# A change to a kernel

A Trainium2 kernel in Tile for eight cores. Each change is traced through the code before it is run; then its result is given, and at the end why.

## The inputs

From the reference program:

~~~python
kernel_name = 'mk_sandwich_d1_jaxref_r8_e9f66d'
~~~

The reference program's inputs, by name, type and shape, before any split over the cores:

~~~text
L0_attn_x: bfloat16 [1, 2048, 256]
L0_attn_wq_codes: bfloat16 [256, 2048]
L0_attn_wq_scales: bfloat16 [8, 2048]
L0_attn_bq: bfloat16 [2048]
L0_attn_wk_codes: bfloat16 [256, 2048]
L0_attn_wk_scales: bfloat16 [8, 2048]
L0_attn_bk: bfloat16 [2048]
L0_attn_wv_codes: bfloat16 [256, 2048]
L0_attn_wv_scales: bfloat16 [8, 2048]
L0_attn_bv: bfloat16 [2048]
L0_attn_wo_codes: bfloat16 [2048, 256]
L0_attn_wo_scales: bfloat16 [64, 256]
L0_attn_bo: bfloat16 [256]
L0_ffn_Wr: bfloat16 [256, 8]
L0_ffn_Wg: bfloat16 [8, 256, 176]
L0_ffn_Wu: bfloat16 [8, 256, 176]
L0_ffn_Wd: bfloat16 [8, 176, 256]
~~~

## The kernel

This version passes the check below.

~~~python
from contextlib import ExitStack
import numpy as np
import concourse.bass as bass
import concourse.tile as tile
from concourse import mybir
ACT = mybir.ActivationFunctionType
ALU = mybir.AluOpType
F32 = mybir.dt.float32
BF16 = mybir.dt.bfloat16
F16 = mybir.dt.float16
_ALL8 = ("core_a", "core_b", "hbm")
S, D, I, E = 2048, 256, 176, 8
NCH = 4
NT = S // 128
EI = E * I
NB = EI // 128
GROUPS = [list(range(8))]
SCALE = 1.0 / float(np.sqrt(128.0))
EPS = 1e-5
def input_shard_spec():
    return {
        "L0_attn_wq_codes": (None, _ALL8), "L0_attn_wq_scales": (None, _ALL8), "L0_attn_bq": (_ALL8,),
        "L0_attn_wk_codes": (None, _ALL8), "L0_attn_wk_scales": (None, _ALL8), "L0_attn_bk": (_ALL8,),
        "L0_attn_wv_codes": (None, _ALL8), "L0_attn_wv_scales": (None, _ALL8), "L0_attn_bv": (_ALL8,),
        "L0_attn_wo_codes": (_ALL8, None), "L0_attn_wo_scales": (_ALL8, None),
    }
def kernel(tc: tile.TileContext, ins: dict, outs: list) -> None:
    nc = tc.nc
    out = outs[0][0]
    g = {k[3:]: v for k, v in ins.items()}
    x = g["attn_x"][0]
    pid = nc.sync.partition_id()
    with ExitStack() as ctx:
        const = ctx.enter_context(tc.sbuf_pool(name="const", bufs=1))
        work = ctx.enter_context(tc.sbuf_pool(name="work", bufs=2))
        ppool = ctx.enter_context(tc.sbuf_pool(name="ppool", bufs=2))
        small = ctx.enter_context(tc.sbuf_pool(name="small", bufs=4))
        ps_s = ctx.enter_context(tc.psum_pool(name="ps_s", bufs=2))
        ps_o = ctx.enter_context(tc.psum_pool(name="ps_o", bufs=2))
        ps_m = ctx.enter_context(tc.psum_pool(name="ps_m", bufs=2))
        ctx.enter_context(tc.manual_schedule())
        x_sb = const.tile([128, NT, D], BF16, name="x_sb")
        xv = x.rearrange("(c p j) d -> c p j d", c=NCH, j=4)
        for q in range(NCH):
            (nc.sync if q % 2 == 0 else nc.scalar).dma_start(out=x_sb[:, 4 * q:4 * q + 4, :], in_=xv[q])
        ident = const.tile([128, 128], F16, name="ident")
        nc.gpsimd.memset(ident[:], 0.0)
        nc.gpsimd.affine_select(out=ident[:], in_=ident[:], compare_op=ALU.not_equal, fill=1.0, base=0,
                                pattern=[[-1, 128]], channel_multiplier=1)
        W = {}
        def load_w(n, dq):
            codes = const.tile([128, 2, 256], BF16, name=f"{n}_codes_sb")
            scl = const.tile([128, 2, 256], BF16, name=f"{n}_scl_sb")
            dq.dma_start(out=codes[:], in_=g[f"attn_{n}_codes"].rearrange("(k p) f -> p k f", p=128))
            sc = g[f"attn_{n}_scales"].rearrange("(k b) f -> b k f", b=4)
            for b in range(4):
                dq.dma_start(out=scl[32 * b:32 * b + 32, :, :], in_=sc[b:b + 1].broadcast_to([32, 2, 256]))
            W[n] = (const.tile([128, 2, 256], BF16, name=f"{n}_sb"), codes, scl)
        def dequant(n, eng):
            w, codes, scl = W[n]
            eng.tensor_tensor(w[:], codes[:], scl[:], ALU.mult)
            W[n] = w
        bias = {}
        def load_b(n, dq):
            t = const.tile([128, 2], BF16, name=f"{n}_raw")
            dq.dma_start(out=t[:], in_=g[f"attn_{n}"].rearrange("(h p) -> p h", p=128))
            bias[n] = (const.tile([128, 2], F32, name=f"{n}_f"), t)
        load_w("wk", nc.sync)
        load_w("wq", nc.scalar)
        load_b("bk", nc.sync)
        load_b("bq", nc.sync)
        load_w("wv", nc.sync)
        load_w("wo", nc.sync)
        load_b("bv", nc.sync)
        bo_sb = const.tile([128, D], BF16, name="bo_sb")
        nc.sync.dma_start(out=bo_sb[:], in_=g["attn_bo"].rearrange("(o d) -> o d", o=1).broadcast_to([128, D]))
        x_own = const.tile([64, NCH, D], BF16, name="x_own")
        xo = x[bass.ds(pid * 64, 2048 - 64 * 7), :]
        nc.sync.dma_start(out=x_own[:], in_=bass.AP(tensor=xo.tensor, offset=xo.offset, ap=[[D, 64], [512 * D, NCH], [1, D]]) if False else
                          x.rearrange("(c r m) d -> r m c d", c=NCH, r=8)[bass.ds(pid, 1)][0])
        wr = const.tile([128, 2, E], BF16, name="wr")
        nc.sync.dma_start(out=wr[:], in_=g["ffn_Wr"].rearrange("(k p) e -> p k e", p=128))
        wg = const.tile([128, 2, EI], BF16, name="wg")
        wu = const.tile([128, 2, EI], BF16, name="wu")
        for t, n in ((wg, "ffn_Wg"), (wu, "ffn_Wu")):
            for k in range(2):
                nc.sync.dma_start(out=t[:, k, :].rearrange("p (e i) -> p e i", e=E),
                                  in_=g[n][:, 128 * k:128 * k + 128, :].rearrange("e p i -> p e i"))
        wd = const.tile([128, NB, D], BF16, name="wd")
        nc.sync.dma_start(out=wd[:], in_=g["ffn_Wd"].rearrange("e i d -> (e i) d").rearrange("(b p) d -> p b d", p=128))
        sel_np = np.zeros((128, 67), np.float16)
        for p in range(128):
            sel_np[p, 4 * (p % 16) + 3] = 1.0
        sel = const.tile([128, 67], F16, name="sel")
        nc.sync.dma_start(out=sel[:], in_=nc.inline_tensor(sel_np, name="sel_c")[:, :])
        esel_np = np.zeros((E, EI), np.float16)
        for e in range(E):
            esel_np[e, e * I:(e + 1) * I] = 0.5
        esel = const.tile([E, EI], F16, name="esel")
        nc.sync.dma_start(out=esel[:], in_=nc.inline_tensor(esel_np, name="esel_c")[:, :])
        ones = const.tile([128, 128], F16, name="ones")
        nc.gpsimd.memset(ones[:], 1.0)
        mhalf = const.tile([128, 4], F32, name="mhalf")
        nc.gpsimd.memset(mhalf[:], -0.5)
        xnT = const.tile([128, 2, S], F16, name="xnT")
        qT = const.tile([128, 2, S], F16, name="qT")
        kT = const.tile([128, 2, S], F16, name="kT")
        v = const.tile([128, NT, 256], F16, name="v")
        xns = {}
        def ln1(q):
            st = small.tile([128, 4, 6], F32, name="st", tag="st")
            mv = small.tile([128, 4, 2], F32, name="mv", tag="mv")
            rs = small.tile([128, 4], F32, name="rs", tag="rs")
            for jj in range(4):
                nc.vector.bn_stats(st[:, jj, :], x_sb[:, 4 * q + jj, :])
            for jj in range(4):
                nc.vector.bn_aggr(mv[:, jj, :], st[:, jj, :])
            nc.vector.tensor_scalar(rs[:], mv[:, :, 1], EPS, None, ALU.add)
            nc.gpsimd.tensor_tensor(rs[:], rs[:], mhalf[:], ALU.pow)
            xn = work.tile([128, 4, D], F16, name="xn", tag="xn")
            xns[q] = xn
            return lambda: [nc.vector.tensor_scalar(xn[:, jj, :], x_sb[:, 4 * q + jj, :], mv[:, jj, 0:1], rs[:, jj:jj + 1], ALU.subtract, ALU.mult)
                            for jj in range(4)]
        def transp(q):
            xn = xns[q]
            tp = ps_m.tile([128, 2, 512], F16, name="tp", tag="m")
            for k in range(2):
                for jj in range(4):
                    nc.tensor.transpose(tp[:, k, 128 * jj:128 * jj + 128], xn[:, jj, 128 * k:128 * k + 128], ident[:])
            nc.scalar.copy(xnT[:, :, 512 * q:512 * q + 512], tp[:])
        def proj(dst, w, b, h, c, eng="v"):
            ps = ps_m.tile([128, 512], F32, name="pj", tag="m")
            for k in range(2):
                nc.tensor.matmul(ps[:], lhsT=W[w][:, k, 128 * h:128 * h + 128], rhs=xnT[:, k, 512 * c:512 * c + 512], start=k == 0, stop=k == 1)
            d = dst[:, h, 512 * c:512 * c + 512]
            if eng == "v":
                nc.vector.tensor_scalar(d, ps[:], bias[b][:, h:h + 1], None, ALU.add)
            else:
                nc.scalar.activation(d, ps[:], ACT.Identity, bias=bias[b][:, h:h + 1])
        def kproj(h, c, eng="v"):
            proj(kT, "wk", "bk", h, c, eng)
        def qproj(h, c, eng="v"):
            proj(qT, "wq", "bq", h, c, eng)
        def vproj(j2):
            ps = ps_m.tile([128, 2, 256], F32, name="pv", tag="m")
            for jj in range(2):
                for k in range(2):
                    j = 2 * j2 + jj
                    nc.tensor.matmul(ps[:, jj, :], lhsT=xnT[:, k, 128 * j:128 * j + 128], rhs=W["wv"][:, k, :], start=k == 0, stop=k == 1)
            nc.scalar.copy(v[:, 2 * j2:2 * j2 + 2, :], ps[:])
        bias_o = const.tile([128, D], F32, name="bias_o")
        def mk_bias_o():
            nc.gpsimd.tensor_copy(bias["bv"][0][:], bias["bv"][1][:])
            bvr = const.tile([128, 2, 128], BF16, name="bvr")
            for h in range(2):
                nc.vector.tensor_scalar(bvr[:, h, :], ones[:], bias["bv"][0][:, h:h + 1], None, ALU.mult)
            ps = ps_m.tile([128, 512], F32, name="bo", tag="m")
            for h in range(2):
                nc.tensor.matmul(ps[:, :D], lhsT=bvr[:, h, :], rhs=W["wo"][:, h, :], start=h == 0, stop=h == 1)
            nc.vector.scalar_tensor_tensor(bias_o[:], bo_sb[:], 0.125, ps[:, :D], ALU.mult, ALU.add)
        seg = {}
        def qk(step):
            s_i, gi = divmod(step, 8)
            c, h = divmod(s_i, 2)
            if gi == 0:
                seg[s_i] = dict(
                    P=ppool.tile([128, NT, 512], F16, name="P", tag="P"),
                    po=ps_o.tile([128, 512], F32, name="po", tag="o"),
                    acc=work.tile([128, 2, 512], F16, name="acc", tag="acc"),
                    accp=work.tile([128, 2, 512], F16, name="accp", tag="accp"))
            P = seg[s_i]["P"]
            s = ps_s.tile([128, 2, 512], F32, name="s", tag="s")
            for i in range(2):
                kb = 2 * gi + i
                nc.tensor.matmul(s[:, i, :], lhsT=kT[:, h, 128 * kb:128 * kb + 128], rhs=qT[:, h, 512 * c:512 * c + 512], start=True, stop=True)
            nc.scalar.activation(P[:, 2 * gi:2 * gi + 2, :], s[:], ACT.Exp, scale=SCALE)
        def pv(step):
            s_i, gi = divmod(step, 8)
            c, h = divmod(s_i, 2)
            sg = seg[s_i]
            P, po = sg["P"], sg["po"]
            for i in range(2):
                kb = 2 * gi + i
                nc.tensor.matmul(po[:], lhsT=v[:, kb, 128 * h:128 * h + 128], rhs=P[:, kb, :], start=kb == 0, stop=kb == NT - 1)
            pg = lambda a: P[:, 2 * a:2 * a + 2, :]
            acc, accp = sg["acc"], sg["accp"]
            if gi == 2:
                nc.gpsimd.tensor_tensor(accp[:], pg(1), pg(2), ALU.add)
            elif gi == 4:
                nc.gpsimd.tensor_tensor(accp[:], accp[:], pg(4), ALU.add)
            elif gi == 3:
                nc.vector.tensor_tensor(acc[:], pg(0), pg(3), ALU.add)
            elif gi in (5, 6, 7):
                nc.vector.tensor_tensor(acc[:], acc[:], pg(gi), ALU.add)
                if gi == 6:
                    nc.vector.tensor_tensor(acc[:], acc[:], accp[:], ALU.add)
        def finish_o(s_i, split=False):
            sg = seg[s_i]
            oT = sg["oT"] = work.tile([128, 512], F16, name="oT", tag=f"oT{s_i % 2}")
            if split:
                nc.scalar.mul(oT[:, :256], sg["po"][:, :256], 1.0 / 256.0)
                nc.vector.tensor_scalar(oT[:, 256:], sg["po"][:, 256:], 1.0 / 256.0, None, ALU.mult)
            else:
                nc.scalar.mul(oT[:], sg["po"][:], 1.0 / 256.0)
        def finish_l(s_i):
            sg = seg[s_i]
            acc = sg["acc"]
            lp = ps_m.tile([128, 512], F32, name="lp", tag="m")
            for t in range(4):
                for i in range(2):
                    nc.tensor.matmul(lp[:, t:t + 1], lhsT=acc[:, i, 128 * t:128 * t + 128], rhs=ones[:, 0:1], start=i == 0, stop=i == 1)
            l256 = small.tile([128, 4], F32, name="l256", tag="l256")
            r = sg["r"] = small.tile([128, 4], F32, name="r", tag="r")
            nc.vector.tensor_scalar(l256[:], lp[:, 0:4], 1.0 / 256.0, None, ALU.mult)
            nc.vector.reciprocal(r[:], l256[:])
        ch = [dict() for _ in range(NCH)]
        def outproj(c, h, t2):
            sg = seg[2 * c + h]
            if h == 0 and t2 == 0:
                ch[c]["t0"] = work.tile([128, 4, D], F32, name="t0", tag="t0")
                ch[c]["part"] = work.tile([128, 4, D], F16, name="part", tag="part")
            ps = ps_m.tile([128, 2, 256], F32, name="op", tag="m")
            for i in range(2):
                t = 2 * t2 + i
                nc.tensor.matmul(ps[:, i, :], lhsT=sg["oT"][:, 128 * t:128 * t + 128], rhs=W["wo"][:, h, :], start=True, stop=True)
            for i in range(2):
                t = 2 * t2 + i
                add = bias_o[:] if h == 0 else ch[c]["t0"][:, t, :]
                dst = ch[c]["t0"] if h == 0 else ch[c]["part"]
                nc.vector.scalar_tensor_tensor(dst[:, t, :], ps[:, i, :], sg["r"][:, t:t + 1], add, ALU.mult, ALU.add)
        def a2a(c):
            part = ch[c]["part"]
            recv = ch[c]["recv"] = work.tile([128, 4, D], F16, name="recv", tag="recv")
            with tc.collective(replica_groups=GROUPS, shared_outs=[recv[:]], sems=1) as cc:
                (rsem,) = cc.sems
                inc = cc.remote_dma_broadcast_einops(
                    recv[:].rearrange("p j d -> p (j d)"), part[:].rearrange("p j d -> p (j d)"),
                    remote_sem=rsem, rearrange="R (S p) f -> S (R p) f")
                cc.wait_inc(rsem, inc, acquire=[recv[:]])
        def post(c, tail=False):
            n = 64
            recv = ch[c]["recv"]
            pa = ps_m.tile([128, 512], F32, name="pa", tag="m")
            for jj in range(4):
                nc.tensor.matmul(pa[:n, :D], lhsT=sel[:, 3 - jj:3 - jj + n], rhs=recv[:, jj, :], start=jj == 0, stop=jj == 3)
            def stats(src):
                st = small.tile([64, 6], F32, name="st2", tag="st2")
                mv = small.tile([64, 2], F32, name="mv2", tag="mv2")
                rs = small.tile([64, 1], F32, name="rs2", tag="rs2")
                nc.vector.bn_stats(st[:], src)
                nc.vector.bn_aggr(mv[:], st[:])
                nc.vector.tensor_scalar(rs[:], mv[:, 1:2], EPS, None, ALU.add)
                nc.gpsimd.tensor_tensor(rs[:], rs[:], mhalf[:n, :1], ALU.pow)
                return mv, rs
            if not tail:
                pas = work.tile([64, D], F32, name="pas", tag="pas")
                nc.scalar.copy(pas[:], pa[:n, :D])
                pa = pas
            mv, rs = stats(pa[:n, :D])
            yield
            yield
            x1 = work.tile([64, D], F32, name="x1", tag="x1")
            nc.vector.tensor_scalar(x1[:], pa[:n, :D], mv[:, 0:1], rs[:], ALU.subtract, ALU.mult)
            nc.vector.tensor_tensor(x1[:], x1[:], x_own[:, c, :], ALU.add)
            mv, rs = stats(x1[:])
            yield
            yield
            xn2 = work.tile([64, D], F16, name="xn2", tag="xn2")
            nc.vector.tensor_scalar(xn2[:], x1[:], mv[:, 0:1], rs[:], ALU.subtract, ALU.mult)
            yield
            tp = ps_m.tile([128, 2, n], F16, name="tp2", tag="m")
            for k in range(2):
                nc.tensor.transpose(tp[:, k, :], xn2[:, 128 * k:128 * k + 128], ident[:n, :n])
            xT = work.tile([128, 2, n], F16, name="xT", tag="xT")
            nc.vector.tensor_copy(xT[:], tp[:])
            yield
            pr = ps_m.tile([128, 512], F32, name="pr", tag="m")
            for k in range(2):
                nc.tensor.matmul(pr[:n, :E], lhsT=xT[:, k, :], rhs=wr[:, k, :], start=k == 0, stop=k == 1)
            lg = small.tile([64, E], F32, name="lg", tag="lg")
            nc.vector.tensor_copy(lg[:], pr[:n, :E])
            m8 = small.tile([64, 8], F32, name="m8", tag="m8")
            nc.vector.max(m8[:], lg[:])
            nm = small.tile([64, 1], F32, name="nm", tag="nm")
            nc.vector.tensor_scalar(nm[:], m8[:, 0:1], -1.0, None, ALU.mult)
            ex = small.tile([64, E], F32, name="ex", tag="ex")
            nc.scalar.activation(ex[:], lg[:], ACT.Exp, bias=nm[:])
            nc.vector.memset(m8[:, 2:8], 3.0e38)
            rep = small.tile([64, E], F32, name="rep", tag="rep")
            nc.vector.match_replace(rep[:], m8[:], lg[:], -3.0e38)
            yield
            rounds = ((0, 6), (6, 11)) if tail else ((0, 4), (4, 8), (8, 11))
            h = work.tile([128, NB, n], BF16, name="h", tag="h")
            cT = small.tile([E, n], F16, name="cT", tag="cT")
            def combine():
                comb = small.tile([64, E], F32, name="comb", tag="comb")
                sm = small.tile([64, 1], F32, name="sm", tag="sm")
                nc.vector.scalar_tensor_tensor(comb[:], rep[:], -3.0e38, ex[:], ALU.is_le, ALU.mult, accum_out=sm[:])
                rc = small.tile([64, 1], F32, name="rc", tag="rc")
                nc.vector.reciprocal(rc[:], sm[:])
                cmb = small.tile([64, E], F16, name="cmb", tag="cmb")
                nc.vector.tensor_scalar(cmb[:], comb[:], rc[:], None, ALU.mult)
                return cmb
            def comb_t(cmb):
                tpc = ps_m.tile([128, n], F16, name="tpc", tag="m")
                nc.tensor.transpose(tpc[:E, :], cmb[:], ident[:n, :n])
                nc.vector.tensor_copy(cT[:], tpc[:E, :])
            def gate_up(b0, b1):
                nb = b1 - b0
                if tail:
                    gu = ps_s.tile([128, 2, 512], F32, name="gu", tag="s")
                else:
                    gu = ps_m.tile([128, 2, 256], F32, name="gu", tag="m")
                for i, w in ((0, wg), (1, wu)):
                    for b in range(b0, b1):
                        for k in range(2):
                            nc.tensor.matmul(gu[:, i, (b - b0) * n:(b - b0 + 1) * n], lhsT=w[:, k, 128 * b:128 * b + 128], rhs=xT[:, k, :], start=k == 0, stop=k == 1)
                th = work.tile([128, nb * n], BF16, name="th", tag=f"th{nb}")
                nc.scalar.activation(th[:], gu[:, 0, :nb * n], ACT.Tanh, scale=0.5)
                return gu, th
            def act_mul(b0, b1, gu, th):
                nb = b1 - b0
                t1 = work.tile([128, nb * n], F32, name="t1", tag=f"t1{nb}")
                nc.vector.scalar_tensor_tensor(t1[:], th[:], 1.0, gu[:, 0, :nb * n], ALU.add, ALU.mult)
                nc.vector.tensor_tensor(t1[:], t1[:], gu[:, 1, :nb * n], ALU.mult)
                return t1
            def scale(b0, b1, t1):
                nb = b1 - b0
                pc = ps_m.tile([128, 512], F32, name="pc", tag="m")
                for b in range(b0, b1):
                    nc.tensor.matmul(pc[:, (b - b0) * n:(b - b0 + 1) * n], lhsT=esel[:, 128 * b:128 * b + 128], rhs=cT[:], start=True, stop=True)
                nc.vector.tensor_tensor(h[:, b0:b1, :], t1[:].rearrange("p (b n) -> p b n", n=n), pc[:, :nb * n].rearrange("p (b n) -> p b n", n=n), ALU.mult)
            if tail:
                gts = [gate_up(b0, b1) for b0, b1 in rounds]
                cmb = combine()
                comb_t(cmb)
                t1s = [act_mul(*b, *gt) for b, gt in zip(rounds, gts)]
                for b, t1 in zip(rounds, t1s):
                    scale(*b, t1)
            else:
                cmb = combine()
                yield
                comb_t(cmb)
                yield
                for b in rounds:
                    gt = gate_up(*b)
                    yield
                    t1 = act_mul(*b, *gt)
                    scale(*b, t1)
                    yield
            py = ps_m.tile([128, 512], F32, name="py", tag="m")
            for b in range(NB):
                nc.tensor.matmul(py[:n, :D], lhsT=h[:, b, :], rhs=wd[:, b, :], start=b == 0, stop=b == NB - 1)
            if not tail:
                pys = work.tile([64, D], F32, name="pys", tag="pys")
                nc.scalar.copy(pys[:], py[:n, :D])
                py = pys
            mv, rs = stats(py[:n, :D])
            yield
            yield
            y = work.tile([64, D], F32, name="y", tag="y")
            nc.vector.tensor_scalar(y[:], py[:n, :D], mv[:, 0:1], rs[:], ALU.subtract, ALU.mult)
            ob = work.tile([64, D], BF16, name="ob", tag="ob")
            nc.vector.tensor_tensor(ob[:], y[:], x1[:], ALU.add)
            yield
            every = work.tile([64, 8, D], BF16, name="every", tag="every")
            with tc.collective(replica_groups=GROUPS, shared_outs=[every[:]], sems=1) as cc:
                (rsem,) = cc.sems
                inc = cc.remote_dma_broadcast_einops(every[:], ob[:], remote_sem=rsem, repeat="R p f -> S p R f")
                cc.wait_inc(rsem, inc, acquire=[every[:]])
            yield
            yield
            nc.sync.dma_start(out=out.rearrange("(c r m) d -> c m r d", c=NCH, r=8)[c], in_=every[:])
        ap0 = ln1(0)
        for n in ("bk", "bq"):
            nc.gpsimd.tensor_copy(bias[n][0][:], bias[n][1][:])
        bias["bk"], bias["bq"] = bias["bk"][0], bias["bq"][0]
        ap0()
        transp(0)
        dequant("wk", nc.vector)
        dequant("wq", nc.vector)
        kproj(0, 0)
        qproj(0, 0)
        dequant("wv", nc.gpsimd)
        ap1 = ln1(1)
        ap1()
        transp(1)
        vproj(0)
        vproj(1)
        dequant("wo", nc.gpsimd)
        ap2 = ln1(2)
        ap2()
        tasks = []
        def at(step, *fns):
            tasks.append([step, iter(fns)])
        def chain(step, gen):
            tasks.append([step, gen])
        at(0, lambda: transp(2), lambda: vproj(2))
        at(0, lambda: kproj(0, 1), lambda: vproj(3))
        at(1, lambda: ln1(3)())
        at(2, lambda: transp(3), lambda: vproj(4))
        at(2, lambda: kproj(0, 2), lambda: vproj(5))
        at(4, lambda: kproj(0, 3), lambda: vproj(6), lambda: qproj(1, 0))
        at(4, lambda: None, lambda: vproj(7), lambda: kproj(1, 0))
        at(8, lambda: kproj(1, 1), mk_bias_o, lambda: kproj(1, 2), lambda: None, lambda: kproj(1, 3))
        for c in range(1, NCH):
            for h in range(2):
                at(16 * c + 8 * h - 3, lambda c=c, h=h: qproj(h, c))
        for c in range(NCH):
            s0 = 16 * c + 8
            at(s0, lambda c=c: finish_o(2 * c), lambda c=c: finish_l(2 * c), lambda: None,
               lambda c=c: outproj(c, 0, 0), lambda c=c: outproj(c, 0, 1))
            if c < NCH - 1:
                s1 = s0 + 8
                at(s1, lambda c=c: finish_o(2 * c + 1), lambda c=c: finish_l(2 * c + 1), lambda: None,
                   lambda c=c: outproj(c, 1, 0), lambda c=c: outproj(c, 1, 1), lambda c=c: a2a(c))
        def run_tasks(step, chains_only=False):
            for t in tasks:
                if chains_only and not hasattr(t[1], "send"):
                    continue
                if t[0] <= step and t[1] is not None:
                    f = next(t[1], StopIteration)
                    if f is StopIteration:
                        t[1] = None
                    elif callable(f):
                        f()
        def post_when_ready(c):
            yield from post(c)
        for c in range(NCH - 1):
            chain(16 * c + 23, post_when_ready(c))
        qk(0)
        for step in range(64):
            if step < 63:
                qk(step + 1)
            run_tasks(step)
            pv(step)
            run_tasks(step, True)
        step = 64
        finish_o(7, split=True)
        finish_l(7)
        outproj(3, 1, 0)
        outproj(3, 1, 1)
        a2a(3)
        while any(t[1] is not None for t in tasks):
            run_tasks(step)
            step += 1
        for _ in post(3, tail=True):
            pass
~~~

## The check

Each version is built for the chip and then run in the instruction-level simulator with its race detector on. The run must end, and the outputs must be finite and agree with the reference within bounds. A version can fail by a data race, a semaphore race, a deadlock, NaN or inf, wrong values, a read of memory that it has not written, or a refusal by the build. The simulator fills memory that was never written with NaN and refuses most reads of bytes that still belong to an earlier tile. Tile gives a tile its slot at its first write; tiles of one tag take their slots in the order in which the code first writes them, while other ready work may be reordered; a deadlock over slots is found when the kernel is built.

## Change 1, to the kernel above

~~~diff
--- before.py
+++ after.py
@@ -14,6 +14,7 @@
 NT = S // 128
 EI = E * I
 NB = EI // 128
+R_LO, R_HI = 2.0 ** -15, 1.0
 GROUPS = [list(range(8))]
 SCALE = 1.0 / float(np.sqrt(128.0))
 EPS = 1e-5
@@ -36,7 +37,7 @@
         ppool = ctx.enter_context(tc.sbuf_pool(name="ppool", bufs=2))
         small = ctx.enter_context(tc.sbuf_pool(name="small", bufs=4))
         ps_s = ctx.enter_context(tc.psum_pool(name="ps_s", bufs=2))
-        ps_o = ctx.enter_context(tc.psum_pool(name="ps_o", bufs=2))
+        ps_o = ctx.enter_context(tc.psum_pool(name="ps_o", bufs=1))
         ps_m = ctx.enter_context(tc.psum_pool(name="ps_m", bufs=2))
         ctx.enter_context(tc.manual_schedule())
         x_sb = const.tile([128, NT, D], BF16, name="x_sb")
@@ -75,9 +76,7 @@
         bo_sb = const.tile([128, D], BF16, name="bo_sb")
         nc.sync.dma_start(out=bo_sb[:], in_=g["attn_bo"].rearrange("(o d) -> o d", o=1).broadcast_to([128, D]))
         x_own = const.tile([64, NCH, D], BF16, name="x_own")
-        xo = x[bass.ds(pid * 64, 2048 - 64 * 7), :]
-        nc.sync.dma_start(out=x_own[:], in_=bass.AP(tensor=xo.tensor, offset=xo.offset, ap=[[D, 64], [512 * D, NCH], [1, D]]) if False else
-                          x.rearrange("(c r m) d -> r m c d", c=NCH, r=8)[bass.ds(pid, 1)][0])
+        nc.sync.dma_start(out=x_own[:], in_=x.rearrange("(c r m) d -> r m c d", c=NCH, r=8)[bass.ds(pid, 1)][0])
         wr = const.tile([128, 2, E], BF16, name="wr")
         nc.sync.dma_start(out=wr[:], in_=g["ffn_Wr"].rearrange("(k p) e -> p k e", p=128))
         wg = const.tile([128, 2, EI], BF16, name="wg")
@@ -102,10 +101,12 @@
         nc.gpsimd.memset(ones[:], 1.0)
         mhalf = const.tile([128, 4], F32, name="mhalf")
         nc.gpsimd.memset(mhalf[:], -0.5)
+        okc = const.tile([64, NCH, 4], F32, name="okc")
         xnT = const.tile([128, 2, S], F16, name="xnT")
         qT = const.tile([128, 2, S], F16, name="qT")
         kT = const.tile([128, 2, S], F16, name="kT")
-        v = const.tile([128, NT, 256], F16, name="v")
+        v = const.tile([128, NT, 2, 129], F16, name="v")
+        nc.gpsimd.memset(v[:, :, :, 128:129], 1.0)
         xns = {}
         def ln1(q):
             st = small.tile([128, 4, 6], F32, name="st", tag="st")
@@ -147,7 +148,7 @@
                 for k in range(2):
                     j = 2 * j2 + jj
                     nc.tensor.matmul(ps[:, jj, :], lhsT=xnT[:, k, 128 * j:128 * j + 128], rhs=W["wv"][:, k, :], start=k == 0, stop=k == 1)
-            nc.scalar.copy(v[:, 2 * j2:2 * j2 + 2, :], ps[:])
+            nc.scalar.copy(v[:, 2 * j2:2 * j2 + 2, :, :128], ps[:].rearrange("p j (h d) -> p j h d", h=2))
         bias_o = const.tile([128, D], F32, name="bias_o")
         def mk_bias_o():
             nc.gpsimd.tensor_copy(bias["bv"][0][:], bias["bv"][1][:])
@@ -159,78 +160,78 @@
                 nc.tensor.matmul(ps[:, :D], lhsT=bvr[:, h, :], rhs=W["wo"][:, h, :], start=h == 0, stop=h == 1)
             nc.vector.scalar_tensor_tensor(bias_o[:], bo_sb[:], 0.125, ps[:, :D], ALU.mult, ALU.add)
         seg = {}
-        def qk(step):
+        def open_seg(s_i):
+            seg[s_i] = dict(P=ppool.tile([128, NT, 512], F16, name="P", tag="P"))
+        def qk(step, nmT=None):
             s_i, gi = divmod(step, 8)
             c, h = divmod(s_i, 2)
             if gi == 0:
-                seg[s_i] = dict(
-                    P=ppool.tile([128, NT, 512], F16, name="P", tag="P"),
-                    po=ps_o.tile([128, 512], F32, name="po", tag="o"),
-                    acc=work.tile([128, 2, 512], F16, name="acc", tag="acc"),
-                    accp=work.tile([128, 2, 512], F16, name="accp", tag="accp"))
+                open_seg(s_i)
             P = seg[s_i]["P"]
             s = ps_s.tile([128, 2, 512], F32, name="s", tag="s")
             for i in range(2):
                 kb = 2 * gi + i
-                nc.tensor.matmul(s[:, i, :], lhsT=kT[:, h, 128 * kb:128 * kb + 128], rhs=qT[:, h, 512 * c:512 * c + 512], start=True, stop=True)
+                nc.tensor.matmul(s[:, i, :], lhsT=kT[:, h, 128 * kb:128 * kb + 128], rhs=qT[:, h, 512 * c:512 * c + 512], start=True, stop=nmT is None)
+                if nmT is not None:
+                    nc.tensor.matmul(s[:, i, :], lhsT=ones[:2, :], rhs=nmT[:], start=False, stop=True)
             nc.scalar.activation(P[:, 2 * gi:2 * gi + 2, :], s[:], ACT.Exp, scale=SCALE)
         def pv(step):
             s_i, gi = divmod(step, 8)
             c, h = divmod(s_i, 2)
             sg = seg[s_i]
-            P, po = sg["P"], sg["po"]
+            if gi == 0:
+                sg["o"] = [ps_o.tile([128, 2, 129], F32, name=f"o{b}", tag=f"o{b}") for b in range(2)]
+            P = sg["P"]
             for i in range(2):
                 kb = 2 * gi + i
-                nc.tensor.matmul(po[:], lhsT=v[:, kb, 128 * h:128 * h + 128], rhs=P[:, kb, :], start=kb == 0, stop=kb == NT - 1)
-            pg = lambda a: P[:, 2 * a:2 * a + 2, :]
-            acc, accp = sg["acc"], sg["accp"]
-            if gi == 2:
-                nc.gpsimd.tensor_tensor(accp[:], pg(1), pg(2), ALU.add)
-            elif gi == 4:
-                nc.gpsimd.tensor_tensor(accp[:], accp[:], pg(4), ALU.add)
-            elif gi == 3:
-                nc.vector.tensor_tensor(acc[:], pg(0), pg(3), ALU.add)
-            elif gi in (5, 6, 7):
-                nc.vector.tensor_tensor(acc[:], acc[:], pg(gi), ALU.add)
-                if gi == 6:
-                    nc.vector.tensor_tensor(acc[:], acc[:], accp[:], ALU.add)
-        def finish_o(s_i, split=False):
+                for t in range(4):
+                    nc.tensor.matmul(sg["o"][t // 2][:, t % 2, :], lhsT=P[:, kb, 128 * t:128 * t + 128], rhs=v[:, kb, h, :],
+                                     start=kb == 0 and t % 2 == 0, stop=kb == NT - 1)
+        ch = [dict() for _ in range(NCH)]
+        def finish_o(s_i):
             sg = seg[s_i]
+            c, h = divmod(s_i, 2)
+            if h == 0:
+                ch[c]["r"] = small.tile([128, 2, 4], F32, name="r", tag="r")
+            r = ch[c]["r"]
+            on = sg["on"] = work.tile([128, 4, 128], F16, name="on", tag="on")
+            for b in range(2):
+                nc.vector.reciprocal(r[:, h, 2 * b:2 * b + 2], sg["o"][b][:, :, 128])
+            for b in range(2):
+                nc.vector.tensor_tensor(on[:, 2 * b:2 * b + 2, :], sg["o"][b][:, :, :128],
+                                        r[:, h, 2 * b:2 * b + 2].unsqueeze(2).broadcast_to([128, 2, 128]), ALU.mult)
+        def turn_o(s_i, eng="a", pool=None):
+            sg = seg[s_i]
+            tp = ps_m.tile([128, 512], F16, name="tpo", tag="m") if pool is None else ps_s.tile([128, 512], F16, name="tpo", tag="s")
+            for t in range(4):
+                nc.tensor.transpose(tp[:, 128 * t:128 * t + 128], sg["on"][:, t, :], ident[:])
             oT = sg["oT"] = work.tile([128, 512], F16, name="oT", tag=f"oT{s_i % 2}")
-            if split:
-                nc.scalar.mul(oT[:, :256], sg["po"][:, :256], 1.0 / 256.0)
-                nc.vector.tensor_scalar(oT[:, 256:], sg["po"][:, 256:], 1.0 / 256.0, None, ALU.mult)
+            if eng == "a":
+                nc.scalar.copy(oT[:], tp[:])
             else:
-                nc.scalar.mul(oT[:], sg["po"][:], 1.0 / 256.0)
-        def finish_l(s_i):
-            sg = seg[s_i]
-            acc = sg["acc"]
-            lp = ps_m.tile([128, 512], F32, name="lp", tag="m")
-            for t in range(4):
-                for i in range(2):
-                    nc.tensor.matmul(lp[:, t:t + 1], lhsT=acc[:, i, 128 * t:128 * t + 128], rhs=ones[:, 0:1], start=i == 0, stop=i == 1)
-            l256 = small.tile([128, 4], F32, name="l256", tag="l256")
-            r = sg["r"] = small.tile([128, 4], F32, name="r", tag="r")
-            nc.vector.tensor_scalar(l256[:], lp[:, 0:4], 1.0 / 256.0, None, ALU.mult)
-            nc.vector.reciprocal(r[:], l256[:])
-        ch = [dict() for _ in range(NCH)]
-        def outproj(c, h, t2):
-            sg = seg[2 * c + h]
-            if h == 0 and t2 == 0:
-                ch[c]["t0"] = work.tile([128, 4, D], F32, name="t0", tag="t0")
-                ch[c]["part"] = work.tile([128, 4, D], F16, name="part", tag="part")
-            ps = ps_m.tile([128, 2, 256], F32, name="op", tag="m")
+                nc.scalar.copy(oT[:, :256], tp[:, :256])
+                nc.vector.tensor_copy(oT[:, 256:], tp[:, 256:])
+        def flags(c):
+            part = ch[c]["part"] = work.tile([128, 4, 260], F16, name="part", tag="part")
+            r = ch[c]["r"]
+            pf = part[:].rearrange("p t f -> p f t")
+            nc.gpsimd.tensor_scalar(pf[:, 256:258, :], r[:], R_LO, None, ALU.is_ge)
+            nc.gpsimd.tensor_scalar(pf[:, 258:260, :], r[:], R_HI, None, ALU.is_le)
+        def outproj(c, t2, hs=(0, 1)):
+            if 0 in hs:
+                ch[c]["ps", t2] = ps_m.tile([128, 2, 256], F32, name="op", tag="m")
+            ps = ch[c]["ps", t2]
             for i in range(2):
                 t = 2 * t2 + i
-                nc.tensor.matmul(ps[:, i, :], lhsT=sg["oT"][:, 128 * t:128 * t + 128], rhs=W["wo"][:, h, :], start=True, stop=True)
-            for i in range(2):
-                t = 2 * t2 + i
-                add = bias_o[:] if h == 0 else ch[c]["t0"][:, t, :]
-                dst = ch[c]["t0"] if h == 0 else ch[c]["part"]
-                nc.vector.scalar_tensor_tensor(dst[:, t, :], ps[:, i, :], sg["r"][:, t:t + 1], add, ALU.mult, ALU.add)
+                for h in hs:
+                    nc.tensor.matmul(ps[:, i, :], lhsT=seg[2 * c + h]["oT"][:, 128 * t:128 * t + 128], rhs=W["wo"][:, h, :],
+                                     start=h == 0 and (i == 0 or len(hs) == 2), stop=h == 1)
+            if 1 in hs:
+                nc.vector.tensor_tensor(ch[c]["part"][:, 2 * t2:2 * t2 + 2, :256], ps[:],
+                                        bias_o[:].unsqueeze(1).broadcast_to([128, 2, 256]), ALU.add)
         def a2a(c):
             part = ch[c]["part"]
-            recv = ch[c]["recv"] = work.tile([128, 4, D], F16, name="recv", tag="recv")
+            recv = ch[c]["recv"] = work.tile([128, 4, 260], F16, name="recv", tag="recv")
             with tc.collective(replica_groups=GROUPS, shared_outs=[recv[:]], sems=1) as cc:
                 (rsem,) = cc.sems
                 inc = cc.remote_dma_broadcast_einops(
@@ -242,7 +243,7 @@
             recv = ch[c]["recv"]
             pa = ps_m.tile([128, 512], F32, name="pa", tag="m")
             for jj in range(4):
-                nc.tensor.matmul(pa[:n, :D], lhsT=sel[:, 3 - jj:3 - jj + n], rhs=recv[:, jj, :], start=jj == 0, stop=jj == 3)
+                nc.tensor.matmul(pa[:n, :260], lhsT=sel[:, 3 - jj:3 - jj + n], rhs=recv[:, jj, :], start=jj == 0, stop=jj == 3)
             def stats(src):
                 st = small.tile([64, 6], F32, name="st2", tag="st2")
                 mv = small.tile([64, 2], F32, name="mv2", tag="mv2")
@@ -253,10 +254,13 @@
                 nc.gpsimd.tensor_tensor(rs[:], rs[:], mhalf[:n, :1], ALU.pow)
                 return mv, rs
             if not tail:
-                pas = work.tile([64, D], F32, name="pas", tag="pas")
-                nc.scalar.copy(pas[:], pa[:n, :D])
+                pas = work.tile([64, 260], F32, name="pas", tag="pas")
+                nc.scalar.copy(pas[:], pa[:n, :260])
                 pa = pas
+                yield
+                yield
             mv, rs = stats(pa[:n, :D])
+            nc.vector.tensor_copy(okc[:, c, :], pa[:n, 256:260])
             yield
             yield
             x1 = work.tile([64, D], F32, name="x1", tag="x1")
@@ -360,17 +364,21 @@
             yield
             y = work.tile([64, D], F32, name="y", tag="y")
             nc.vector.tensor_scalar(y[:], py[:n, :D], mv[:, 0:1], rs[:], ALU.subtract, ALU.mult)
-            ob = work.tile([64, D], BF16, name="ob", tag="ob")
-            nc.vector.tensor_tensor(ob[:], y[:], x1[:], ALU.add)
-            yield
-            every = work.tile([64, 8, D], BF16, name="every", tag="every")
+            wid = D + 1 if tail else D
+            ob = work.tile([64, wid], BF16, name="ob", tag=f"ob{wid}")
+            nc.vector.tensor_tensor(ob[:, :D], y[:], x1[:], ALU.add)
+            if tail:
+                nc.vector.tensor_reduce(out=ob[:, D:], in_=okc[:].rearrange("p c h -> p (c h)"), op=ALU.add, axis=mybir.AxisListType.X)
+            yield
+            every = work.tile([64, 8, wid], BF16, name="every", tag=f"every{wid}")
             with tc.collective(replica_groups=GROUPS, shared_outs=[every[:]], sems=1) as cc:
                 (rsem,) = cc.sems
                 inc = cc.remote_dma_broadcast_einops(every[:], ob[:], remote_sem=rsem, repeat="R p f -> S p R f")
                 cc.wait_inc(rsem, inc, acquire=[every[:]])
             yield
             yield
-            nc.sync.dma_start(out=out.rearrange("(c r m) d -> c m r d", c=NCH, r=8)[c], in_=every[:])
+            nc.sync.dma_start(out=out.rearrange("(c r m) d -> c m r d", c=NCH, r=8)[c], in_=every[:, :, :D])
+            ch[c]["every"] = every
         ap0 = ln1(0)
         for n in ("bk", "bq"):
             nc.gpsimd.tensor_copy(bias[n][0][:], bias[n][1][:])
@@ -406,14 +414,10 @@
         for c in range(1, NCH):
             for h in range(2):
                 at(16 * c + 8 * h - 3, lambda c=c, h=h: qproj(h, c))
-        for c in range(NCH):
-            s0 = 16 * c + 8
-            at(s0, lambda c=c: finish_o(2 * c), lambda c=c: finish_l(2 * c), lambda: None,
-               lambda c=c: outproj(c, 0, 0), lambda c=c: outproj(c, 0, 1))
-            if c < NCH - 1:
-                s1 = s0 + 8
-                at(s1, lambda c=c: finish_o(2 * c + 1), lambda c=c: finish_l(2 * c + 1), lambda: None,
-                   lambda c=c: outproj(c, 1, 0), lambda c=c: outproj(c, 1, 1), lambda c=c: a2a(c))
+        for s_i in range(7):
+            at(8 * s_i + 8, lambda s_i=s_i: finish_o(s_i), lambda: None, lambda s_i=s_i: turn_o(s_i))
+        for c in range(NCH - 1):
+            at(16 * c + 19, lambda c=c: flags(c), lambda c=c: outproj(c, 0), lambda c=c: outproj(c, 1), lambda c=c: a2a(c))
         def run_tasks(step, chains_only=False):
             for t in tasks:
                 if chains_only and not hasattr(t[1], "send"):
@@ -436,13 +440,58 @@
             pv(step)
             run_tasks(step, True)
         step = 64
-        finish_o(7, split=True)
-        finish_l(7)
-        outproj(3, 1, 0)
-        outproj(3, 1, 1)
+        finish_o(7)
+        flags(3)
+        outproj(3, 0, (0,))
+        outproj(3, 1, (0,))
+        turn_o(7, "av", ps_s)
+        outproj(3, 0, (1,))
+        outproj(3, 1, (1,))
         a2a(3)
         while any(t[1] is not None for t in tasks):
             run_tasks(step)
             step += 1
         for _ in post(3, tail=True):
             pass
+        okp = ps_m.tile([128, 512], F32, name="okp", tag="m")
+        nc.tensor.matmul(okp[:1, :8], lhsT=ones[:64, 0:1], rhs=ch[3]["every"][:, :, D], start=True, stop=True)
+        oks = const.tile([1, 1], mybir.dt.int32, name="oks")
+        with nc.allow_low_precision("counts are small integers"):
+            nc.vector.tensor_reduce(out=oks[:], in_=okp[:1, :8], op=ALU.add, axis=mybir.AxisListType.X)
+        n_ok = nc.values_load(oks[0:1, 0:1], min_val=0, max_val=4 * 8 * 2048)
+        def neg_max(c, h):
+            tr = ps_m.tile([128, 512], F32, name="tr", tag="m")
+            for t in range(4):
+                q0 = 512 * c + 128 * t
+                mx = small.tile([128, 2], F32, name="mx", tag="mx")
+                for half in range(2):
+                    s = ps_s.tile([128, 2, 512], F32, name="s", tag="s")
+                    for i in range(2):
+                        k0 = 512 * (2 * half + i)
+                        nc.tensor.matmul(s[:, i, :], lhsT=qT[:, h, q0:q0 + 128], rhs=kT[:, h, k0:k0 + 512], start=True, stop=True)
+                    nc.vector.tensor_reduce(out=mx[:, half:half + 1], in_=s[:].rearrange("p a b -> p (a b)"), op=ALU.max, axis=mybir.AxisListType.X)
+                nm = small.tile([128, 1], F32, name="nmx", tag="nmx")
+                nc.vector.tensor_scalar(nm[:], mx[:, 0:1], mx[:, 1:2], -1.0, ALU.max, ALU.mult)
+                hl = small.tile([128, 2], BF16, name="hl", tag="hl")
+                nc.vector.tensor_copy(hl[:, 0:1], nm[:])
+                nc.vector.tensor_tensor(hl[:, 1:2], nm[:], hl[:, 0:1], ALU.subtract)
+                nc.tensor.matmul(tr[:2, 128 * t:128 * t + 128], lhsT=hl[:], rhs=ident[:], start=True, stop=True)
+            nmT = small.tile([2, 512], BF16, name="nmT", tag="nmT")
+            nc.vector.tensor_copy(nmT[:], tr[:2, :])
+            return nmT
+        with tc.If(n_ok < 4 * 8 * 2048):
+            for c in range(NCH):
+                for h in range(2):
+                    s_i = 2 * c + h
+                    nmT = neg_max(c, h)
+                    for step in range(8 * s_i, 8 * s_i + 8):
+                        qk(step, nmT)
+                        pv(step)
+                    finish_o(s_i)
+                    turn_o(s_i)
+                flags(c)
+                outproj(c, 0)
+                outproj(c, 1)
+                a2a(c)
+                for _ in post(c):
+                    pass
~~~

### Trace

1. The diff, in order.
- Adds constants `R_LO, R_HI`.
- `ps_o` goes to `bufs=1`; the dead `xo` form goes.
- `okc` [64,4,4] F32 is new. `v` becomes [128,16,2,129] with a column of ones; `vproj` writes `:128`.
- `qk` takes an optional `nmT`. `pv` swaps its operands and writes tags `o0`, `o1`; `acc`, `accp` and `finish_l` go.
- `finish_o` normalises into `on`; `turn_o` transposes; `flags` fills `part` columns 256-259; `outproj` accumulates both heads in PSUM.
- `part` and `recv` grow to 260 columns. `post` reads 260, gains two yields and stores `okc`.
- The tail's `ob` and `every` have 257 columns.
- The task table changes. After the tail come a count, `values_load` and a `tc.If` fallback.

2. PSUM space. `ps_s` holds [128,2,512] F32, 4096 bytes, two banks in two slots: 4. `ps_o` has two tags of 2·129·4 = 1032 bytes, one bank each, one slot: 2. `ps_m` has two slots of one bank: 2. The total is 8 of 8 banks. `tpo` under tag `s` takes 1024 bytes of a larger slot, so it fits.

3. Accumulation in `o0`. At kb=0, t=0 has `start=kb==0 and t % 2 == 0` true and clears the bank's bits. It sets columns 0-128. Then t=1 writes columns 129-257 without start, so clear bits make it overwrite. By the bits, at kb=1 both add, and at kb=15 both still add. The Trainium skill's PSUM page names this idiom: one `first_mm` in the bank, disjoint columns afterwards. No group is cleared midway.

4. `outproj`. With both heads, i=0 runs h=0 start and h=1 add; then i=1 starts, clearing bits of a finished i=0 sum whose data stay. With `hs=(0,)`, only i=0 starts and i=1 overwrites; by the bits, `hs=(1,)` adds to both. By the bits, correct in each form.

5. Is an `o` slot overwritten before it is read? With one slot per tag, segment 0 ends at `pv(7)`. At step 8, `run_tasks(8)` issues `finish_o(0)` and then `pv(8)` first writes segment 1's tiles. At step 56 `finish_o(6)` likewise precedes `pv(56)`. `finish_o(7)` follows the loop. Readers precede the next writer in program order, so the release can occur.

6. Can the two `m` slots jam? Chain c starts at 16c+23 and advances twice per step. With the added yields, its first `gate_up` is advance 12, second in step 16c+28, and `act_mul` is advance 13, step 16c+29. For c=0, step 29 brings `qproj(0, 2)`: one `m` tile, read at once by Vector. The slots hold `gu` and `pj`, and `pc` can follow either's release. For c=1 step 45 is the same; for c=2 step 61 brings none. Advance 18 of chain 2, at step 63, evacuates `py` to `pys`. Then `outproj(3, 0, (0,))` and `outproj(3, 1, (0,))` hold both slots while `turn_o(7, "av", ps_s)` uses the other pool. No cycle.

7. Ordering of heads: `turn_o(2c+1)` runs at 16c+18, `flags` at 16c+19, the two `outproj` at 20 and 21, `a2a` at 22, `post` at 23. For c=3 `turn_o(6)` runs at 58. `part` receives 0:256 from `outproj` and 256:260 from the two GpSimd writes, both SBUF only. All 1040 columns are written before the exchange.

8. The numbers. `on` is o/l and the second matmul adds heads, then `bias_o`; the former 1/256 cancelled with `l256`, so the algebra agrees. Each `okc` entry is a sum over 8 cores, 8 when all hold. A row sums 16·8 = 128; 512 rows over the cores give 65536 = `4 * 8 * 2048`. BF16 holds 128 exactly. Every core reads the same gathered total, so all take the same branch.

9. Operands. `finish_o` has one PSUM tensor input per Vector instruction. `okp` reads `every[:, :, D]`, filled by the collective from `ob[:, D:]`, written by the reduce. `okc` has four writers before the reduce, c=0..2 in the chains and c=3 in the tail. `v`'s column 128 comes from the memset. No unwritten read appears.

10. The fallback. `nmT` is [2,512] BF16 against `ones[:2, :]`, adding high and low halves of the negative maximum to scores before `Exp`. `tr` holds one `m` slot while the `s` slots rotate. Tiles are opened anew by `open_seg`, and `flags`, `outproj`, `a2a`, `post` run in the same order. Indices stay inside 2048.

11. The two sum reductions. The later one is
`with nc.allow_low_precision("counts are small integers"):` around a `tensor_reduce` with `op=ALU.add` into int32 `oks`. The earlier one, in the tail, is `nc.vector.tensor_reduce(out=ob[:, D:], ... op=ALU.add, ...)`, with `ob` BF16. Is it covered by a similar context? None encloses `post`, and the kernel opens none at the top. An additive reduction whose output is 16 bits is the plainest case of low-precision accumulation, which the check lists among the builder's refusals. The value 128 being exact does not help, as dtype is what a builder can see. The other reductions are `max` into F32, and `accum_out=sm[:]` is F32.

12. Against this, the Trainium skill does not say how the builder tests reductions, so the refusal is inferred from the int32 wrapper. Unlike a data fault, it would come at build on every schedule.

13. Weighing. Banks, bits, slots, counts and writers hold. The unwrapped BF16 additive reduce into `ob[:, D:]` stands out as an operation of the kind the code itself guards elsewhere. The forecast is a refusal at build, with real doubt; the next risk would be the collectives inside the conditional.

Verdict before the run: the build refuses it (chance of passing: 40 in 100).

### Result

The version was refused by the build.

~~~text
ValueError: Not accumulating in float32! This might be a precision bug. Fix or silence `with nc.allow_low_precision(reason=...):`
~~~

## Why change 1 failed

Another version passed the same check. Against the failing version:

~~~diff
--- before.py
+++ after.py
@@ -186,7 +186,7 @@
                 kb = 2 * gi + i
                 for t in range(4):
                     nc.tensor.matmul(sg["o"][t // 2][:, t % 2, :], lhsT=P[:, kb, 128 * t:128 * t + 128], rhs=v[:, kb, h, :],
-                                     start=kb == 0 and t % 2 == 0, stop=kb == NT - 1)
+                                     start=kb == 0 and t % 2 == 0, stop=kb == NT - 1 and t % 2 == 1)
         ch = [dict() for _ in range(NCH)]
         def finish_o(s_i):
             sg = seg[s_i]
@@ -225,7 +225,7 @@
                 t = 2 * t2 + i
                 for h in hs:
                     nc.tensor.matmul(ps[:, i, :], lhsT=seg[2 * c + h]["oT"][:, 128 * t:128 * t + 128], rhs=W["wo"][:, h, :],
-                                     start=h == 0 and (i == 0 or len(hs) == 2), stop=h == 1)
+                                     start=h == 0 and (i == 0 or len(hs) == 2), stop=h == 1 and (i == 1 or len(hs) == 2))
             if 1 in hs:
                 nc.vector.tensor_tensor(ch[c]["part"][:, 2 * t2:2 * t2 + 2, :256], ps[:],
                                         bias_o[:].unsqueeze(1).broadcast_to([128, 2, 256]), ALU.add)
@@ -368,7 +368,8 @@
             ob = work.tile([64, wid], BF16, name="ob", tag=f"ob{wid}")
             nc.vector.tensor_tensor(ob[:, :D], y[:], x1[:], ALU.add)
             if tail:
-                nc.vector.tensor_reduce(out=ob[:, D:], in_=okc[:].rearrange("p c h -> p (c h)"), op=ALU.add, axis=mybir.AxisListType.X)
+                with nc.allow_low_precision("counts up to 128 are exact in bf16"):
+                    nc.vector.tensor_reduce(out=ob[:, D:], in_=okc[:].rearrange("p c h -> p (c h)"), op=ALU.add, axis=mybir.AxisListType.X)
             yield
             every = work.tile([64, 8, wid], BF16, name="every", tag=f"every{wid}")
             with tc.collective(replica_groups=GROUPS, shared_outs=[every[:]], sems=1) as cc:
~~~

In `post(3, tail=True)` the change emits `nc.vector.tensor_reduce(out=ob[:, D:], ..., op=ALU.add, ...)`. Its destination is declared `ob = work.tile([64, wid], BF16, ...)`, so this sum has a 16-bit result. No `nc.allow_low_precision` context encloses the call.

The builder refuses with "Not accumulating in float32!". The rule comes from the message: a reduction that does not accumulate in float32 must be fixed or wrapped in that context. The message names no instruction, but the passing version differs only in the context around the BF16 reduce and in the `stop` flags of two matmuls, which set no output dtype, so the BF16 reduce is the one. The only other new additive reduce, into int32 `oks`, already sits inside `with nc.allow_low_precision("counts are small integers"):`. The reduces in `neg_max` use `ALU.max` into F32, and `accum_out=sm[:]` is F32.

The repair's third hunk puts the same call inside `with nc.allow_low_precision("counts up to 128 are exact in bf16"):`. That silences the check and leaves the dtype alone. It is sound here: `okc` holds 4·4 = 16 entries per row, each a count of at most 8, so the sum is an integer no greater than 128, which bf16 represents exactly.

The message reports no fault of bytes, bank or semaphore, only of the reduction's dtype. The first two hunks change only `stop`; this run, which ended at the build, does not show whether they were needed.

On a chip. The build refuses this version, so no program exists and nothing reaches a chip.

The trace in hindsight. The forecast was right. Step 11 decided it: it sets the unwrapped BF16 reduce beside the wrapped int32 one. One clause of step 11 is false: the check as printed does not list low-precision accumulation among the builder's refusals; it names only "a refusal by the build". The wrapper around the int32 reduce was the only printed evidence. The counts in the other steps hold. Recounted: 4 + 2 + 2 = 8 banks; 4·260 = 1040 columns; 16·8 = 128 per row and 512·128 = 65536; advance 12 of chain 0 falls in step 28 and advance 13 in step 29, where `qproj(0, 2)` is due.

Step 12 admitted that the builder's test was inferred from the wrapper; the message confirms it. The risk named in step 13, the collectives inside the conditional, is also in the passing version, which passed the check.

To carry over. When a change adds a `tensor_reduce` with `ALU.add`, check the dtype of its output tile: anything but float32 needs an enclosing `nc.allow_low_precision`, even where the values are exact, and a wrapper on a sibling call does not cover it.
